# A change to a kernel

A Trainium2 kernel in raw Bass. Each change is traced through the code before it is run; then its result is given, and at the end why.

## The inputs

From the reference program:

~~~python
kernel_name = 'mk_metaformer_d1_conv_nhwc256_r4_6ef7ac'
~~~

The reference program's inputs, by name, type and shape:

~~~text
x: float32 [4, 48, 48, 64]
L0_conv_W_qkv: float32 [64, 192]
L0_conv_b_qkv: float32 [192]
L0_conv_W_proj: float32 [64, 64]
L0_conv_b_proj: float32 [64]
L0_ffn_router_w: float32 [8, 64]
L0_ffn_w1: float32 [8, 682, 64]
L0_ffn_w2: float32 [8, 64, 682]
L0_ffn_w3: float32 [8, 682, 64]
~~~

## The kernel

This version passes the check below. Parts that the changes do not touch are left out, as marked.

~~~python
from contextlib import ExitStack
import numpy as np
import concourse.bass as bass
from concourse import mybir
F32 = mybir.dt.float32
BF16 = mybir.dt.bfloat16
U32 = mybir.dt.uint32
U16 = mybir.dt.uint16
I32 = mybir.dt.int32
ALU = mybir.AluOpType
ACT = mybir.ActivationFunctionType
AX = mybir.AxisListType.X
P = 128
BATCH, SIDE, C = 4, 48, 64
HEADS, HD = 8, 8
WIN, DIL, SHIFT = 8, 2, 4
N = WIN * WIN
TOKENS = BATCH * SIDE * SIDE
TILES = TOKENS // P
PER_IMAGE = SIDE * SIDE // N
G = 4
GROUPS = TILES // G
QKV = 3 * C
E, H = 8, 682
FULL = H // P
# ... lines 26 to 39 stand in the diff
assert SUB == 3 and all(x * THIRD >> THIRD_SHIFT == x // SUB for x in range(TOKENS // P + SUB + 1))
MASKED_PER_IMAGE = PER_IMAGE // 3
MASK_TILE = BATCH * (PER_IMAGE - MASKED_PER_IMAGE) // 2
# ... lines 43 to 50 stand in the diff
B_IDENT, B_TRI, B_ONES, B_MASK = 0, 128, 256, 384
B_COLS = 448
def build(nc, x_win, x_res, w_qkv, w_proj, router, w13, w2, kf, kb, tok_id, pad_rows, out):
    ctx = ExitStack()
    with ctx:
        def sb(name, shape, dt=F32):
            return ctx.enter_context(nc.sbuf_tensor(name, shape, dt))
        def sem(name):
            return ctx.enter_context(nc.semaphore(name))
        rows_dram = nc.dram_tensor("expert_rows", (E * REGION, ROW), U32, kind="Internal").ap()
        x_all = sb("x_all", [P, TILES, C])
        res_all = sb("res_all", [P, TILES, C])
        wqkv_sb = sb("wqkv_sb", [C + 1, QKV])
        wext = sb("wext", [C + 1, 2 * P + C])
        wproj_sb = sb("wproj_sb", [C + 1, C])
        router_sb = sb("router_sb", [P, 2 * E])
# ... lines 67 to 73 stand in the diff
        pair = consts[:, K_PAIR:K_PAIR + N]
        head_mask = consts[:, K_HEADMASK:K_HEADMASK + HEADS]
# ... lines 76 to 78 left out
        ident_b = constb[:, B_IDENT:B_IDENT + P]
# ... lines 80 to 106 left out
        ln2_var = sb("ln2_var", [P, G])
        ln2_vare = sb("ln2_vare", [P, G])
# ... lines 109 to 116 stand in the diff
        top_i = sb("top_i", [P, G, E], U32)
        top_if = sb("top_if", [P, G, 2])
# ... lines 119 to 140 left out
        zero8 = sb("zero8", [P, E])
        minus_half = sb("minus_half", [P, G])
# ... lines 143 to 162 stand in the diff
        ps_log = ps[0][:, 0:G * E]
        ps_qkv = [ps[1], ps[2]]
        ps_pos = ps[1][:, QKV + C + 2 * C:QKV + C + 2 * C + G * E]
        ps_turn = ps[3][:, 0:P + N]
        ps_score = [ps[4], ps[5]]
        ps_pt = ps[6]
# ... lines 169 to 184 stand in the diff
        s_xt, s_xtc = sem("xt_ps"), sem("xt_sb")
        s_qkv, s_ropem, s_qkbd, s_vbd = sem("qkv_ps"), sem("rope_mul"), sem("qk_bd_done"), sem("v_bd_done")
        s_turn, s_qktc, s_kbd = sem("turn_ps"), sem("qkt_sb"), sem("k_bd_done")
        s_score, s_max, s_sub, s_exp = sem("score_ps"), sem("max_done"), sem("sub_done"), sem("exp_done")
        s_pt, s_ptc = sem("pt_ps"), sem("pt_sb")
        s_pv, s_rden, s_att = sem("pv_ps"), sem("rden_done"), sem("att_done")
        s_ot, s_otc = sem("ot_ps"), sem("ot_sb")
        s_proj, s_t = sem("proj_ps"), sem("t_done")
# ... lines 193 to 199 stand in the diff
        s_pos, s_place, s_place2, s_slotf, s_slotu = sem("pos_ps"), sem("place"), sem("place2"), sem("slot_f"), sem("slot_u")
        s_rows, s_meta = sem("rows_done"), sem("rows_meta")
# ... lines 202 to 216 stand in the diff
            def ok(t):
# ... lines 218 to 227 stand in the diff
        def tiles_of(tg):
# ... lines 229 to 242 stand in the diff
                eng.wait_ge(s, v)
            elif v > 0:
                eng.wait_ge(s, min(v, TILES * scale))
        def hold(eng):
            eng.nop(nofuse=True)
        @block.sync
        def _(sp):
            sp.dma_start(x_all[:, 0:FIRST_TILES, :], x_win[:, 0:FIRST_TILES, :]).then_inc(x_in, 16)
            sp.dma_start(consts[:], kf).then_inc(c_in, 16)
            sp.dma_start(wqkv_sb[:], w_qkv).then_inc(w_in, 16)
            for dst, src in ((constb[:].bitcast(U16), kb), (tok_sb[:], tok_id), (pad_sb[:], pad_rows)):
                sp.dma_start(dst, src).then_inc(cb_in, 16)
            for dst, src in ((wproj_sb[:], w_proj), (router_sb[:], router)):
                sp.dma_start(dst, src).then_inc(wr_in, 16)
# ... lines 257 to 283 stand in the diff
                    sp.dma_start(out_v[:, tiles_of(tg), :], res_all[:, tiles_of(tg), :]).then_inc(s_tout, 16)
            groups(sp, body)
            sp.wait_ge(s_tile, 2)
            for e in range(E):
                at = sp.value_load(padrow_i[0:1, e:e + 1], min_val=e * REGION, max_val=e * REGION + TOKENS)
                sp.dma_start(rows_dram[bass.ds(at, SLOTS), :].rearrange("(c p) r -> p c r", p=P),
                             pad_sb[:]).then_inc(s_pad, 16)
            sp.wait_ge(s_pad, 16 * E)
            sp.wait_ge(s_scat, 16 * 2 * TILES)
            start = 0
            for e in range(E):
                end = sp.value_load(ends_i[0:1, e:e + 1], min_val=e + 1, max_val=MAX_TILES)
                with sp.Fori(start, end) as n:
# ... lines 297 to 311 stand in the diff
            pe.wait_ge(c_in, 16)
            pe.wait_ge(wext_s, 3)
            pe.wait_ge(w_in, 16)
            pe.wait_ge(init_s, 4)
            def step(b, j, ok, masked):
                s = b + j
                t, par = s - LAG_PV, (j - LAG_PV) % 2
                if ok(t):
# ... lines 320 to 323 left out
                    for pr in range(4):
                        for w in range(2):
                            mm = pe.matmul(ps_pv[w * N:(w + 1) * N, pr * 18:(pr + 1) * 18],
# ... lines 327 to 330 left out
                if ok(t):
                    after(pe, s_exp, t, 0)
                    after(pe, s_ptc, t, 1)
                    for pr in range(4):
                        mm = pe.transpose(ps_pt[:, pr * P:(pr + 1) * P], probs[:, par, 2 * pr:2 * pr + 2, :], ident)
# ... lines 336 to 347 left out
                if ok(t):
# ... lines 349 to 351 left out
                    mm = pe.matmul(ps_score[par][:, :], qkt[:, par, 0:P], k_bd[:, par, :, :], start=True, stop=not masked)
                    if masked:
                        mm = pe.matmul(ps_score[par][:, :], ident_b, mask_b.unsqueeze(1).to_broadcast([P, HEADS, N]), start=False, stop=True)
# ... lines 355 to 368 left out
                if j == 1 and ok(tg):
# ... lines 370 to 372 left out
                    for m in range(2):
                        mm = pe.transpose(ps_xn2t[:, m * P:(m + 1) * P], xn2[:, 2 * m:2 * m + 2, :], ident)
                    mm.then_inc(s_x2t, G)
                if j == 2 and ok(tg):
# ... lines 377 to 379 left out
                    for m in range(2):
                        mm = pe.matmul(ps_log[:, m * 2 * E:(m + 1) * 2 * E], xn2_t[:, m, :], router_sb[:], start=True, stop=True)
# ... lines 382 to 393 left out
                if ok(t):
# ... lines 395 to 400 left out
                    for w in range(2):
                        mm = pe.matmul(ps_qkv[par][:, 2 * P + w * C:2 * P + (w + 1) * C],
# ... lines 403 to 406 left out
                if ok(t):
# ... lines 408 to 415 left out
                    pe.transpose(ps_xt, xn[:, j, :], ident).then_inc(s_xt, 1)
            def body(b, ok, masked):
                if isinstance(b, int) and b == LAG_PROJ:
                    pe.wait_ge(wr_in, 32)
                    pe.wait_ge(cb_in, 48)
                for j in range(G):
                    step(b, j, ok, masked)
            groups(pe, body)
            pe.wait_ge(s_counted, TILES + G)
# ... lines 425 to 484 stand in the diff
        def _(act):
            act.wait_ge(c_in, 16)
            act.wait_ge(init_s, 4)
            def step(b, j, ok, masked):
                s = b + j
                t, par = s - LAG_OT, (j - LAG_OT) % 2
                if ok(t):
                    after(act, s_ot, t, 0)
                    after(act, s_proj, t, 2)
                    act.activation(att_t[0:C, par, :], ps_ot, ACT.Copy).then_inc(s_otc, 1)
                t, par = s - LAG_PT, (j - LAG_PT) % 2
                if ok(t):
                    after(act, s_pt, t, 0)
                    after(act, s_pv, t, 2)
                    act.activation(pt[:, par, :, :], ps_pt[:, :], ACT.Copy).then_inc(s_ptc, 1)
                t, par = s - LAG_V, (j - LAG_V) % 2
                if ok(t):
# ... lines 502 to 506 left out
                    v = ps_qkv[par][:, 2 * P:2 * P + 2 * C].rearrange("p (w a d) -> p w a d", w=2, d=2 * HD)
                    for h in range(2):
# ... lines 509 to 518 stand in the diff
                    after(act, s_score, t, 2)
                    after(act, s_kbd, t, 2)
                    act.activation(qkt[:, par, :], ps_turn, ACT.Copy).then_inc(s_qktc, 1)
                tg = b - 3 * G
                if j == 1 and ok(tg):
                    after(act, s_x2t, tg, -(G - 1))
                    act.activation(xn2_t[:].rearrange("p a d -> p (a d)"), ps_xn2t, ACT.Copy).then_inc(s_x2tc, G)
                if j == 2 and ok(tg):
                    after(act, s_log, tg, -(G - 1))
                    after(act, s_idx, tg, 1)
                    act.activation(logits[:].rearrange("p a d -> p (a d)"), ps_log, ACT.Copy).then_inc(s_logc, G)
# ... lines 530 to 534 left out
                if ok(t):
                    after(act, s_xt, t, 0)
                    after(act, s_qkv, t, 2)
                    act.activation(xt[0:C, par, :, :].rearrange("p (w r) n -> p w r n", r=2),
                                   ps_xt.rearrange("p (w n) -> p w n", w=2).unsqueeze(2).to_broadcast([C, 2, 2, N]), ACT.Copy).then_inc(s_xtc, 1)
            def body(b, ok, masked):
                for j in range(G):
# ... lines 542 to 596 stand in the diff
            def ln1_total(tg):
                after(dve, s1mean, tg, 1)
                dve.reduce_sum(ln1_sum[:], x_all[:, tiles_of(tg), :], AX).then_inc(s1sum, G)
            def ln1_average(tg):
                after(dve, s1sum, tg, -(G - 1))
                after(dve, s1c, tg, 1)
                dve.tensor_scalar(ln1_mean[:], ln1_sum[:], 1.0 / C, None, ALU.mult).then_inc(s1mean, G)
# ... lines 604 to 624 left out
            def pick(tg):
                after(dve, s_logc, tg, -(G - 1))
                hold(dve)
                for g in range(G):
                    mm = dve.max(top[:, g, :], logits[:, g, :])
                mm.then_inc(s_max8, G)
            def pick_numbers(tg):
                after(dve, s_max8, tg, -(G - 1))
                hold(dve)
                for g in range(G):
                    mm = dve.max_index(top_i[:, g, :], top[:, g, :], logits[:, g, :])
# ... lines 636 to 680 left out
            def step(b, j, ok):
# ... lines 682 to 710 left out
                if ok(t):
                    after(dve, s_ropem, t, 0)
                    after(dve, s_turn, t, 2)
                    for w in range(2):
                        own = slice(w * N, (w + 1) * N)
                        mm = dve.tensor_tensor(qk_bd[own, par, :, w, :], rope[own, 0, :, :], rope[own, 1, :, :], ALU.add)
# ... lines 717 to 774 left out
            for w in range(2):
                for g in range(G):
                    mm = dve.tensor_copy(v_bd[:, g, w, :, 16:18], v_mask.unsqueeze(1).to_broadcast([P, 4, 2]))
# ... lines 778 to 780 left out
            src = wqkv_sb[:, 0:P].rearrange("p (g h d) -> p g h d", h=2, d=2)
            dst = wext[:, P:2 * P].rearrange("p (g h d) -> p g h d", h=2, d=2)
            dve.tensor_copy(dst[:, :, 0, :], src[:, :, 1, :])
            dve.tensor_copy(dst[:, :, 1, :], src[:, :, 0, :]).then_inc(wext_s, 1)
# ... lines 785 to 787 left out
            def body(b, ok, masked):
                if isinstance(b, int) and b == FIRST_TILES - 2 * G:
                    dve.wait_ge(rest_in, 32)
                if isinstance(b, int) and b == LAG_PROJ:
# ... lines 792 to 804 stand in the diff
            dve.wait_ge(s_tstep, 1)
            dve.tensor_scalar(til_f[:], cnt_f[:], float(SLOTS - 1), None, ALU.add).then_inc(s_tstep, 1)
            dve.tensor_tensor(padrow_f[:], cnt_f[:], region_base, ALU.add).then_inc(s_tstep, 1)
# ... lines 808 to 815 left out
            dve.tensor_scalar(til_m[:], til_f[:], float(THIRD), None, ALU.mult).then_inc(s_tstep, 1)
# ... lines 817 to 824 left out
            dve.wait_ge(s_tstep, 12)
# ... lines 826 to 865 stand in the diff
        def _(pool):
# ... lines 867 to 869 left out
            def center(x, mean, c, sq, s_mean, s_c, s_sq, s_var, s_norm, tg):
                after(pool, s_mean, tg, -(G - 1))
                after(pool, s_norm, tg, 1)
                pool.tensor_tensor(c[:], x, mean[:].unsqueeze(2).to_broadcast([P, G, C]), ALU.subtract).then_inc(s_c, G)
# ... lines 874 to 876 left out
            def scale1(tg, half):
# ... lines 878 to 883 left out
                pool.tensor_tensor(xn[:, a:a + 2, :], ln1_c[:, a:a + 2, :], ln1_rstd[:, a:a + 2].unsqueeze(2).to_broadcast([P, 2, C]), ALU.mult).then_inc(s1xn, 2)
            def scatter(tg, picks):
                for i in picks:
                    pool.indirect_dma_start(rows_dram, bass.IndirectOffsetOnAxis(ap=slot_u[:, i // 2, i % 2:i % 2 + 1], axis=0),
                                            rows[:, i // 2, i % 2, :], None).then_inc(s_scat, 16)
            def fill_meta(tg):
                after(pool, s_scat, tg, 1, 32)
# ... lines 891 to 899 stand in the diff
                after(pool, s_rows, tg, -(G - 1))
                hold(pool)
# ... lines 902 to 904 left out
            def body(b, ok, masked):
                if isinstance(b, int) and b == FIRST_TILES - 2 * G:
                    pool.wait_ge(rest_in, 32)
                if isinstance(b, int) and b == 4 * G:
                    pool.wait_ge(cb_in, 48)
                for j in range(G):
                    tg = b - 4 * G
                    if j == 1 and ok(tg):
                        fill_meta(tg)
                    if j >= 1 and ok(tg):
                        scatter(tg, ((), (0, 1), (2, 3, 4), (5, 6, 7))[j])
                    tg = b - 3 * G
                    if j == 0 and ok(tg):
                        after(pool, s2vare, tg, -(G - 1))
# ... lines 919 to 933 stand in the diff
                    if j == 2 and ok(tg):
                        scale1(tg, 0)
                    if j == 3 and ok(tg):
                        scale1(tg, 1)
                    tg = b - 2 * G
# ... lines 939 to 976 stand in the diff
    for img in range(BATCH):
        for w in range(PER_IMAGE):
            (masked if w >= PER_IMAGE - MASKED_PER_IMAGE else wins).append((img, w))
    src, dst = [], []
    for img, w in wins + masked:
        block, d = divmod(w, DIL * DIL)
        bh, bw = divmod(block, n_side)
        dh, dw = divmod(d, DIL)
        base = (img * PER_IMAGE + w) * N
        for n in range(N):
            i, j = divmod(n, WIN)
            row = (bh * WIN * DIL + i * DIL + dh + SHIFT) % SIDE
# ... lines 989 to 992 left out
def constants():
    kf = np.zeros((P, K_COLS), np.float32)
    kf[:, K_IDENT:K_IDENT + P] = np.eye(P)
    half = HD // 4
    inv = (1.0 / 10000.0 ** (np.arange(half, dtype=np.float32) / half)).astype(np.float32)
    tok = np.arange(P) % N
    for ax, pos in enumerate((tok // WIN, tok % WIN)):
        ang = pos[:, None].astype(np.float32) * inv
        for hh in range(2):
            for d in range(half):
                for head in range(HEADS):
                    col = head * HD + ax * (HD // 2) + hh * half + d
                    for which, scale in enumerate((HD ** -0.5, 1.0)):
                        kf[:, K_COS + which * C + col] = np.cos(ang[:, d]) * scale
                        kf[:, K_SIN + which * C + col] = np.sin(ang[:, d]) * scale * (1, -1)[hh == 0]
    kf[np.arange(P), K_PAIR + np.arange(P) % N] = 1
    kf[np.arange(P), K_HEADMASK + (np.arange(P) % C) // HD] = 1
    kf[np.arange(P), K_VMASK + np.arange(P) // N] = 1
    kf[:, K_IOTA:K_IOTA + E] = np.arange(E)
    kf[:, K_BASE:K_BASE + E] = np.arange(E) * REGION
    kb = np.zeros((P, B_COLS), np.float32)
    kb[:, B_IDENT:B_IDENT + P] = np.eye(P)
    kb[:, B_TRI:B_TRI + P] = np.arange(P)[:, None] < np.arange(P)[None, :]
# ... lines 1016 to 1025 stand in the diff
    x = np.asarray(x)
# ... lines 1027 to 1038 stand in the diff
        w2t[0:k, :, c, :] = w2[:, :, c * P:c * P + k].transpose(2, 0, 1)
    router = np.zeros((P, 2 * E), np.float32)
    router[0:C, 0:E] = np.asarray(L0_ffn_router_w).T
    router[C:2 * C, E:2 * E] = np.asarray(L0_ffn_router_w).T
    kf, kb, tok_id, pad = constants()
    arrays = {
# ... lines 1045 to 1051 stand in the diff
    out = nc.dram_tensor("out", (TOKENS + SLOTS, C), F32, kind="ExternalOutput").ap()
    build(nc, out=out, **args)
    r = run_bass_kernel_spmd(nc, [arrays], core_ids=[0])
    rows = np.asarray(r.results[0]["out"])
    y = np.empty((TOKENS, C), np.float32)
    y[dst] = rows[0:TOKENS]
    return y.reshape(x.shape)
~~~

## The check

Each version is built for the chip and then run in the instruction-level simulator with its race detector on. The run must end, and the outputs must be finite and agree with the reference within bounds. A version can fail by a data race, a semaphore race, a deadlock, NaN or inf, wrong values, a read of memory that it has not written, or a refusal by the build. The simulator fills memory that was never written with NaN and refuses most reads of bytes that still belong to an earlier tile.

## Change 1, to the kernel above

~~~diff
--- before.py
+++ after.py
@@ -26,14 +26,13 @@
 REST = H - FULL * P
 CHUNKS = FULL + 1
 assert CHUNKS == 6
-HALF_BLOCKS = (2 * FULL + 2) // 2
-WHALF = HALF_BLOCKS * P
+WCOLS = CHUNKS * P
+RING = 3
 SLOTS = 384
 SUB = SLOTS // P
 REGION = TOKENS + SLOTS
 MAX_TILES = 2 * TOKENS // SLOTS + E
-PARTS = 3 * C // 2
-ROW = PARTS + 2
+ROW = C + 2
 EPS_C, EPS_T = 1e-6, 1e-5
 BIG = -1.0e30
 THIRD, THIRD_SHIFT = 171, 9
@@ -43,8 +42,8 @@
 LAG_QKV, LAG_ROPE, LAG_TURN, LAG_KBD, LAG_V, LAG_SCORE, LAG_MAX, LAG_PT, LAG_PV, LAG_OT, LAG_PROJ = 1, 2, 2, 3, 3, 4, 5, 6, 7, 8, 8
 FILL_GROUPS = 5
 DRAIN_GROUPS = 4
-LAST_SPLIT = FILL_GROUPS + E - 1
-assert (LAST_SPLIT + 1) * G == MASK_TILE + LAG_SCORE
+LAST_UNMASKED = FILL_GROUPS + E - 1
+assert (LAST_UNMASKED + 1) * G == MASK_TILE + LAG_SCORE
 FIRST_TILES = 5 * G
 K_IDENT, K_COS, K_SIN, K_PAIR, K_HEADMASK, K_VMASK, K_IOTA, K_BASE = 0, 128, 256, 384, 448, 456, 458, 466
 K_COLS = 474
@@ -67,7 +66,7 @@
         w2_sb = sb("w2_sb", [P, E, CHUNKS, C])
         consts = sb("consts", [P, K_COLS])
         constb = sb("constb", [P, B_COLS], BF16)
-        tok_sb = sb("tok_sb", [P, TILES], U32)
+        tok_sb = sb("tok_sb", [P, TILES])
         pad_sb = sb("pad_sb", [P, SUB, ROW], U32)
         ident = consts[:, K_IDENT:K_IDENT + P]
         cos_sin = consts[:, K_COS:K_COS + 2 * P]
@@ -109,8 +108,7 @@
         ln2_rstd = sb("ln2_rstd", [P, G])
         xn2 = sb("xn2", [P, G, C])
         xn2_t = sb("xn2_t", [P, 2, P])
-        split_r = sb("split_r", [P, G, C])
-        parts = sb("parts", [P, G, 3, C], BF16)
+        xkeep = sb("xkeep", [P, G, C])
         rows = sb("rows", [P, G, 2, ROW], U32)
         logits = sb("logits", [P, G, E])
         top = sb("top", [P, G, E])
@@ -143,20 +141,19 @@
         ends_i = sb("ends_i", [P, E], I32)
         padrow_f = sb("padrow_f", [P, E])
         padrow_i = sb("padrow_i", [P, E], I32)
-        wraw = sb("wraw", [P, WHALF])
-        wparts = sb("wparts", [P, 3, WHALF], BF16)
-        wsp = sb("wsp", [P, E, 2, 3, WHALF], BF16)
-        xin = sb("xin", [P, SUB, ROW], U32)
-        meta = sb("meta", [P, SUB, 2], U32)
-        meta_next = sb("meta_next", [P, SUB, 2], U32)
-        xs = sb("xs", [P, 2, SLOTS], BF16)
-        gate_h = sb("gate_h", [P, 2, SLOTS])
-        hid = sb("hid", [P, 3, SLOTS])
+        w13_sb = sb("w13_sb", [P, E, CHUNKS, P])
+        xin = sb("xin", [P, SUB, C + ROW], U32)
+        meta = sb("meta", [P, SUB, 2])
+        meta_next = sb("meta_next", [P, SUB, 2])
+        token = sb("token", [P, SUB], U32)
+        xs = sb("xs", [P, SLOTS])
+        gate_h = sb("gate_h", [P, RING, SLOTS])
+        hid = sb("hid", [P, CHUNKS, SLOTS])
         y_t = sb("y_t", [P, SLOTS])
         y_a = sb("y_a", [P, SUB, C])
-        y_b = sb("y_b", [P, SUB, C])
         y_out = sb("y_out", [P, SUB, C])
-        ps = [ctx.enter_context(nc.psum_tensor(f"bank{i}", [P, 512], F32)) for i in range(8)]
+        banks = ctx.enter_context(nc.psum_tensor("bank", [P, 8, 512], F32))
+        ps = [banks[:, i, :] for i in range(8)]
         ps_xt = ps[0][0:C, 0:P]
         ps_ot = ps[0][0:C, P:2 * P]
         ps_xn2t = ps[0][:, 2 * P:4 * P]
@@ -169,16 +166,17 @@
         ps_pv = ps[7][:, 0:72]
         ps_proj = ps[7][:, 128:128 + C]
         ps_cnt = ps[7][:, 320:320 + E]
-        ps_x = [ps[0][:, :].bitcast(BF16), ps[7][:, :].bitcast(BF16)]
-        ps_h = [ps[1][:, 0:SLOTS], ps[2][:, 0:SLOTS]]
-        ps_g = [ps[3][:, 0:SLOTS], ps[4][:, 0:SLOTS]]
-        ps_y = ps[5][:, 0:SLOTS]
+        ps_h = [ps[2 * r][:, 0:SLOTS] for r in range(RING)]
+        ps_g = [ps[2 * r + 1][:, 0:SLOTS] for r in range(RING)]
+        rest = banks[:, 2 * (FULL % RING):2 * (FULL % RING) + 2, 0:SLOTS // 2]
+        ps_x = ps[6][:, 0:SLOTS]
         ps_yt = ps[6][:, 0:SLOTS]
+        ps_y = ps[7][:, 0:SLOTS]
         c_in, cb_in = sem("float_consts_in"), sem("other_consts_in")
         x_in, res_in, rest_in = sem("first_x_in"), sem("first_residual_in"), sem("rest_in")
         s_half = sem("minus_half_set")
         s_dummy = sem("dummy_rows_stored")
-        w_in, wr_in, w2_in = sem("w_qkv_in"), sem("w_proj_and_router_in"), sem("w2_in")
+        w_in, wr_in, we_in = sem("w_qkv_in"), sem("w_proj_and_router_in"), sem("expert_weights_in")
         init_s = sem("init_done")
         wext_s = sem("wext_done")
         s1sum, s1mean, s1c, s1sq, s1var, s1vare, s1rstd, s1xn = [sem("ln1_" + n) for n in ("sum", "mean", "c", "sq", "var", "vare", "rstd", "xn")]
@@ -193,7 +191,7 @@
         s_tout = sem("t_stored")
         s2sum, s2mean, s2c, s2sq, s2var, s2vare, s2rstd, s2xn = [sem("ln2_" + n) for n in ("sum", "mean", "c", "sq", "var", "vare", "rstd", "xn")]
         s_x2t, s_x2tc, s_log, s_logc = sem("xn2t_ps"), sem("xn2t_sb"), sem("logits_ps"), sem("logits_sb")
-        s_hi, s_rest, s_mid, s_lo = sem("high_part"), sem("rest_of_high"), sem("middle_part"), sem("low_part")
+        s_keep = sem("xn2_kept")
         s_max8, s_idx, s_idxf, s_topd, s_tope = sem("max8"), sem("idx8"), sem("idx_f"), sem("top_d"), sem("top_e")
         s_z, s_gden, s_grec, s_gates = sem("z_two"), sem("gate_den"), sem("gate_rec"), sem("gates_done")
         s_chosen, s_members, s_gsum, s_counted, s_tstep = sem("chosen_done"), sem("members_done"), sem("group_sum"), sem("counted_done"), sem("tile_count_step")
@@ -202,15 +200,12 @@
         s_scat = sem("rows_scattered")
         s_pad = sem("pads_stored")
         s_cnt, s_tile = sem("count_ps"), sem("tile_counts")
-        s_wraw, s_wstack, s_wfree = sem("wraw_in"), sem("w_stacked"), sem("wparts_free")
-        s_whi, s_wrest, s_wmid, s_wlo = sem("w_high"), sem("w_rest_of_high"), sem("w_middle"), sem("w_low")
-        s_xin, s_x2, s_xs = sem("xin_in"), sem("x_ps"), [sem("xs_middle_high_sb"), sem("xs_high_low_sb")]
-        s_h, s_g, s_silu, s_hid, s_yc = sem("h_ps"), sem("g_ps"), sem("silu_done"), sem("hid_done"), sem("y_chunk")
-        s_ytsb, s_yt = sem("yt_sb"), sem("yt_ps")
-        s_yb, s_yout, s_added = sem("y_b"), sem("y_out_done"), sem("y_added")
-        s_tailmeta, s_nextmeta = sem("tail_meta"), sem("next_meta")
-        w13_rows = w13.rearrange("e p f -> (e p) f")
-        wsp_flat = wsp[:].rearrange("p e h i f -> p (e h i f)")
+        s_xin, s_x2, s_xs = sem("xin_in"), sem("x_ps"), sem("xs_sb")
+        s_h, s_silu, s_hid = sem("h_and_g_ps"), sem("silu_done"), sem("hid_done")
+        s_yc, s_ytsb, s_yt, s_ya = sem("y_ps"), sem("yt_sb"), sem("yt_ps"), sem("y_even_half")
+        s_yout = [sem(f"y_out_{c}") for c in range(SUB)]
+        s_added = [sem(f"y_added_{c}") for c in range(SUB)]
+        s_meta, s_meta_next = sem("meta_of_tail"), sem("meta_of_next")
         out_v = out[0:TOKENS, :].rearrange("(t p) c -> p t c", p=P)
         block = ctx.enter_context(nc.Block())
         def groups(eng, body):
@@ -218,10 +213,9 @@
                 return not isinstance(t, int) or 0 <= t < TILES
             for g in range(FILL_GROUPS):
                 body(g * G, ok, False)
-            with eng.Fori(FILL_GROUPS * G, LAST_SPLIT * G, G) as b:
+            with eng.Fori(FILL_GROUPS * G, (LAST_UNMASKED + 1) * G, G) as b:
                 body(b, ok, False)
-            body(LAST_SPLIT * G, ok, False)
-            with eng.Fori((LAST_SPLIT + 1) * G, TILES - G, G) as b:
+            with eng.Fori((LAST_UNMASKED + 1) * G, TILES - G, G) as b:
                 body(b, ok, True)
             for g in range(GROUPS - 1, GROUPS + DRAIN_GROUPS):
                 body(g * G, ok, True)
@@ -229,14 +223,6 @@
             if isinstance(tg, int):
                 return bass.ds(tg, G)
             return bass.ds(nc.s_assert_within(tg, 0, TILES - G, skip_runtime_bounds_check_because="the loops step through whole groups"), G)
-        def split_group(b, masked):
-            if not masked and (not isinstance(b, int) or b == LAST_SPLIT * G):
-                return b - FILL_GROUPS * G
-            return None
-        def within(v, last):
-            if isinstance(v, int):
-                return v
-            return nc.s_assert_within(v, 0, last, skip_runtime_bounds_check_because="the first loop has a group for every expert but the last")
         def after(eng, s, t, back, scale=1):
             v = (t - back + 1) * scale if scale != 1 else t - back + 1
             if not isinstance(v, int):
@@ -257,27 +243,11 @@
             sp.dma_start(res_all[:, 0:FIRST_TILES, :], x_res[:, 0:FIRST_TILES, :]).then_inc(res_in, 16)
             sp.dma_start(x_all[:, FIRST_TILES:, :], x_win[:, FIRST_TILES:, :]).then_inc(rest_in, 16)
             sp.dma_start(res_all[:, FIRST_TILES:, :], x_res[:, FIRST_TILES:, :]).then_inc(rest_in, 16)
-            sp.dma_start(w2_sb[:], w2).then_inc(w2_in, 16)
-            sp.dma_start(wraw[:], w13[0]).then_inc(s_wraw, 16)
+            sp.dma_start(w2_sb[:], w2).then_inc(we_in, 16)
+            sp.dma_start(w13_sb[:], w13).then_inc(we_in, 16)
             sp.wait_ge(x_in, 16)
             sp.dma_start(out[TOKENS:TOKENS + SLOTS, :].rearrange("(c p) d -> p c d", p=P), x_all[:, 0:SUB, :]).then_inc(s_dummy, 16)
-            sp.nop(nofuse=True).then_inc(s_wfree, G)
             def body(b, ok, masked):
-                wt = split_group(b, masked)
-                if wt is not None:
-                    sp.wait_ge(s_wlo, wt + G)
-                    for half in range(2):
-                        src = wparts[half * C:(half + 1) * C, :, :]
-                        at = within(wt * (2 * 3 * WHALF // G) + half * 3 * WHALF, E * 2 * 3 * WHALF - 3 * WHALF)
-                        lower = wsp_flat[C:2 * C, bass.ds(at, 3 * WHALF)].rearrange("p (i f) -> p i f", i=3)
-                        sp.dma_start(wsp_flat[0:C, bass.ds(at, 3 * WHALF)], src.rearrange("p i f -> p (i f)")).then_inc(s_wstack, 16)
-                        sp.dma_start(lower[:, 0:1, :], src[:, 1:2, :]).then_inc(s_wstack, 16)
-                        sp.dma_start(lower[:, 1:3, :], src[:, 0:1, :].to_broadcast([C, 2, WHALF])).then_inc(s_wstack, 16)
-                    if not isinstance(b, int):
-                        row = within(wt * (P // G) + P, (E - 1) * P)
-                        sp.dma_start(wraw[:], w13_rows[bass.ds(row, P), :]).then_inc(s_wraw, 16)
-                        sp.wait_ge(s_wstack, wt * (6 * 16 // G) + 6 * 16)
-                        sp.nop(nofuse=True).then_inc(s_wfree, G)
                 tg = b - 2 * G
                 if ok(tg):
                     after(sp, s_t, tg, -(G - 1))
@@ -297,15 +267,18 @@
                     row0 = nc.s_assert_within((n - start) * SLOTS + e * REGION, e * REGION, e * REGION + TOKENS,
                                               skip_runtime_bounds_check_because="an expert's tiles hold at most all tokens")
                     sp.wait_ge(s_x2, n + 1)
-                    sp.wait_ge(s_nextmeta, n + 1)
-                    sp.dma_start(xin[:], rows_dram[bass.ds(row0, SLOTS), :].rearrange("(c p) r -> p c r", p=P)).then_inc(s_xin, 16)
+                    sp.wait_ge(s_meta_next, n + 1)
+                    tile_rows = rows_dram[bass.ds(row0, SLOTS), :].rearrange("(c p) r -> p c r", p=P)
+                    sp.dma_start(xin[:, :, 0:C], tile_rows[:, :, 0:C]).then_inc(s_xin, 16)
+                    sp.dma_start(xin[:, :, C:C + ROW], tile_rows).then_inc(s_xin, 16)
                 start = end
             sp.wait_ge(s_x2, start + 1)
-            sp.wait_ge(s_nextmeta, start + 1)
-            sp.dma_start(xin[:], pad_sb[:]).then_inc(s_xin, 16)
+            sp.wait_ge(s_meta_next, start + 1)
+            sp.dma_start(xin[:, :, 0:C], pad_sb[:, :, 0:C]).then_inc(s_xin, 16)
+            sp.dma_start(xin[:, :, C:C + ROW], pad_sb[:]).then_inc(s_xin, 16)
             sp.wait_ge(s_tout, 16 * GROUPS)
-            sp.wait_ge(s_dummy, 16)
-            sp.wait_ge(s_added, (start + 1) * (16 * SUB))
+            for c in range(SUB):
+                sp.wait_ge(s_added[c], start * 16 + 32)
             hold(sp)
         @block.tensor
         def _(pe):
@@ -425,60 +398,58 @@
             after(pe, s_place, TILES - 1, 0)
             pe.matmul(ps_cnt, ones_b, counted[:], start=True, stop=True).then_inc(s_cnt, 1)
             def turn_rows(n):
-                pe.wait_ge(s_xin, (n + 1) * 16)
-                for k in range(2):
-                    for c in range(SUB):
-                        mm = pe.transpose(ps_x[k][:, c * P:(c + 1) * P], xin[:, c, 0:PARTS].bitcast(BF16)[:, k * C:(k + 2) * C], ident_b)
+                pe.wait_ge(s_xin, (n + 1) * 32)
+                if not isinstance(n, int):
+                    pe.wait_ge(s_yout[SUB - 1], n + 1)
+                hold(pe)
+                for c in range(SUB):
+                    mm = pe.transpose(ps_x[:, c * P:(c + 1) * P],
+                                      xin[:, c, 0:2 * C].bitcast(F32), ident)
                 mm.then_inc(s_x2, 1)
             def hidden(n, e, c):
                 q = n * CHUNKS + c
                 if c == 0:
-                    pe.wait_ge(s_xs[0], n + 1)
+                    pe.wait_ge(s_xs, n + 1)
                 pe.wait_ge(s_hid, q + 1)
-                for which in range(1 if c == FULL else 2):
-                    dst = (ps_h, ps_g)[which][c % 2][:, :]
-                    half, block = divmod(2 * c + which, HALF_BLOCKS)
-                    for part in range(3):
-                        if c == 0 and which == 0 and part == 2:
-                            pe.wait_ge(s_xs[1], n + 1)
-                        mm = pe.matmul(dst, wsp[:, e, half, part, block * P:(block + 1) * P], xs[:, part // 2, :],
-                                       start=(part == 0), stop=(part == 2))
-                    mm.then_inc((s_h, s_g)[which], 1)
-            def down(n, e, c):
-                pe.wait_ge(s_hid, n * CHUNKS + (c + 3))
-                if c == 0:
-                    pe.wait_ge(s_ytsb, n + 1)
-                half = c % 2
-                mm = pe.matmul(ps_y[half * C:(half + 1) * C, :], w2_sb[:, e, c, :], hid[:, c % 3, :],
-                               start=(c < 2), stop=(c >= CHUNKS - 2))
+                hold(pe)
+                if c < FULL:
+                    pe.matmul(ps_h[c % RING], w13_sb[0:C, e, c, :], xs[0:C, :], start=True, stop=True)
+                    pe.matmul(ps_g[c % RING], w13_sb[C:2 * C, e, c, :], xs[C:2 * C, :], start=True, stop=True).then_inc(s_h, 1)
+                else:
+                    half = SLOTS // 2
+                    pe.matmul(ps_h[c % RING][:, 0:half], w13_sb[0:C, e, c, :], xs[0:C, 0:half], start=True, stop=True)
+                    pe.matmul(ps_g[c % RING][:, 0:half], w13_sb[C:2 * C, e, c, :], xs[C:2 * C, half:], start=True, stop=True).then_inc(s_h, 1)
+            def down(n, e, pair_no):
+                pe.wait_ge(s_hid, n * CHUNKS + (RING + 2 * pair_no + 2))
+                hold(pe)
+                for half in range(2):
+                    c = 2 * pair_no + half
+                    mm = pe.matmul(ps_y[half * C:(half + 1) * C, :], w2_sb[:, e, c, :], hid[:, c, :],
+                                   start=(c < 2), stop=(c >= CHUNKS - 2))
                 mm.then_inc(s_yc, 1)
             def turn_y(k):
                 pe.wait_ge(s_ytsb, k + 1)
-                pe.wait_ge(s_yb, k + 1)
+                hold(pe)
                 for c in range(SUB):
                     mm = pe.transpose(ps_yt[:, c * P:(c + 1) * P], y_t[:, c * P:(c + 1) * P], ident)
                 mm.then_inc(s_yt, 1)
-            pe.wait_ge(s_wstack, 6 * 16 * E)
-            pe.wait_ge(w2_in, 16)
+            pe.wait_ge(we_in, 32)
             turn_rows(0)
             start = 0
             for e in range(E):
                 end = pe.value_load(ends_i[0:1, e:e + 1], min_val=e + 1, max_val=MAX_TILES)
                 with pe.Fori(start, end) as n:
                     hidden(n, e, 0)
+                    hidden(n, e, 1)
                     turn_y(n)
-                    hidden(n, e, 1)
                     hidden(n, e, 2)
+                    hidden(n, e, 3)
                     down(n, e, 0)
-                    hidden(n, e, 3)
-                    down(n, e, 1)
                     hidden(n, e, 4)
                     hidden(n, e, 5)
+                    turn_rows(n + 1)
+                    down(n, e, 1)
                     down(n, e, 2)
-                    turn_rows(n + 1)
-                    down(n, e, 3)
-                    down(n, e, 4)
-                    down(n, e, 5)
                 start = end
             turn_y(start)
         @block.scalar
@@ -509,10 +480,6 @@
                         mm = act.activation(v_bd[:, (j - LAG_V) % G, :, :, h * HD:(h + 1) * HD], v[:, :, :, h * HD:(h + 1) * HD],
                                             ACT.Copy, scale=v_mask[:, h:h + 1])
                     mm.then_inc(s_vbd, 1)
-                wt = split_group(b, masked)
-                if j == 3 and wt is not None:
-                    act.wait_ge(s_wrest, wt + G)
-                    act.activation(wparts[:, 1, :], wraw[:], ACT.Copy).then_inc(s_wmid, G)
                 t, par = s - LAG_TURN, (j - LAG_TURN) % 2
                 if ok(t):
                     after(act, s_turn, t, 0)
@@ -542,55 +509,50 @@
                     step(b, j, ok, masked)
                     tg = b - 4 * G
                     if j == 0 and ok(tg):
-                        after(act, s_lo, tg, -(G - 1))
+                        after(act, s_keep, tg, -(G - 1))
                         after(act, s_scat, tg, 1, 32)
                         for k in range(2):
-                            mm = act.activation(rows[:, :, k, 0:PARTS].bitcast(BF16), parts[:].rearrange("p g i d -> p g (i d)"), ACT.Copy)
+                            mm = act.activation(rows[:, :, k, 0:C].bitcast(F32), xkeep[:], ACT.Copy)
                         mm.then_inc(s_rows, G)
                     tg = b - 3 * G
                     if j == 1 and ok(tg):
                         after(act, s2xn, tg, -(G - 1))
                         after(act, s_rows, tg, 1)
-                        act.activation(parts[:, :, 1, :], xn2[:], ACT.Copy).then_inc(s_hi, G)
-                    if j == 2 and ok(tg):
-                        after(act, s_rest, tg, -(G - 1))
-                        act.activation(parts[:, :, 0, :], split_r[:], ACT.Copy).then_inc(s_mid, G)
+                        act.activation(xkeep[:], xn2[:], ACT.Copy).then_inc(s_keep, G)
                     if j == 3 and ok(tg):
                         after(act, s_topd, tg, -(G - 1))
                         after(act, s_z, tg, 1)
                         after(act, s_gates, tg, 1)
                         act.activation(top_e[:], top_d[:], ACT.Exp).then_inc(s_tope, G)
-                    wt = split_group(b, masked)
-                    if j == 1 and wt is not None:
-                        act.wait_ge(s_wraw, wt * (16 // G) + 16)
-                        act.wait_ge(s_wfree, wt + G)
-                        act.activation(wparts[:, 0, :], wraw[:], ACT.Copy).then_inc(s_whi, G)
             groups(act, body)
             act.activation(gate_h[:, 0, 0:E], ident[:, 0:E], ACT.Silu)
             def copy_rows(n):
                 act.wait_ge(s_x2, n + 2)
-                act.activation(xs[:, 0, :], ps_x[0][:, 0:SLOTS], ACT.Copy).then_inc(s_xs[0], 1)
+                act.activation(xs[:], ps_x, ACT.Copy).then_inc(s_xs, 1)
             copy_rows(0)
             start = 0
             for e in range(E):
                 end = act.value_load(ends_i[0:1, e:e + 1], min_val=e + 1, max_val=MAX_TILES)
                 with act.Fori(start, end) as n:
                     for c in range(CHUNKS):
-                        q = n * CHUNKS + c
-                        act.wait_ge(s_h, q + 1)
-                        act.wait_ge(s_hid, q + 1)
-                        rows_c = P if c < FULL else C
-                        act.activation(gate_h[0:rows_c, c % 2, :], ps_h[c % 2][0:rows_c, :], ACT.Silu).then_inc(s_silu, 1)
+                        act.wait_ge(s_h, n * CHUNKS + (c + 1))
+                        hold(act)
+                        if c < FULL:
+                            mm = act.activation(gate_h[:, c % RING, :], ps_h[c % RING], ACT.Silu)
+                        else:
+                            mm = act.activation(gate_h[0:C, c % RING, :].rearrange("p (a t) -> p a t", a=2), rest[0:C], ACT.Silu)
+                        mm.then_inc(s_silu, 1)
                     copy_rows(n + 1)
-                    act.wait_ge(s_yc, n * CHUNKS + (CHUNKS + 3))
-                    act.wait_ge(s_yt, n + 1)
-                    act.activation(y_t[:], ps_y[:, :], ACT.Copy).then_inc(s_ytsb, 1)
+                    act.wait_ge(s_yc, (n + 1) * (CHUNKS // 2))
+                    hold(act)
+                    act.activation(y_t[:], ps_y, ACT.Copy).then_inc(s_ytsb, 1)
                 start = end
         @block.vector
         def _(dve):
             dve.memset(xt[C:C + 1, :, :, :], 1.0).then_inc(init_s, 1)
             dve.memset(att_t[C:C + 1, :, :], 1.0).then_inc(init_s, 1)
             dve.memset(y_t[:], 0.0).then_inc(s_ytsb, 1)
+            dve.memset(hid[C:2 * C, FULL, :], 0.0)
             dve.memset(qk_bd[:], 0.0).then_inc(init_s, 1)
             dve.memset(zero8[:], 0.0).then_inc(s_tile, 1)
             dve.memset(counted[:], 0.0).then_inc(s_counted, G)
@@ -792,13 +754,6 @@
                     dve.wait_ge(res_in, 16)
                 for j in range(G):
                     step(b, j, ok)
-                    wt = split_group(b, masked)
-                    if j == 2 and wt is not None:
-                        dve.wait_ge(s_whi, wt + G)
-                        dve.tensor_tensor(wraw[:], wraw[:], wparts[:, 0, :], ALU.subtract).then_inc(s_wrest, G)
-                    if j == 3 and wt is not None:
-                        dve.wait_ge(s_wmid, wt + G)
-                        dve.tensor_tensor(wparts[:, 2, :], wraw[:], wparts[:, 1, :], ALU.subtract).then_inc(s_wlo, G)
             groups(dve, body)
             dve.wait_ge(s_cnt, 1)
             dve.tensor_copy(cnt_f[:], ps_cnt).then_inc(s_tstep, 1)
@@ -826,40 +781,55 @@
             dve.tensor_tensor_scan(ends_f[:], til_m[:], zero8[:], 0.0, ALU.add, ALU.add).then_inc(s_tstep, 1)
             dve.wait_ge(s_tstep, 13)
             dve.tensor_copy(ends_i[:], ends_f[:]).then_inc(s_tile, 1)
-            dve.engine_nop().then_inc(s_hid, 2)
+            dve.engine_nop().then_inc(s_hid, RING)
             dve.engine_nop().then_inc(s_x2, 1)
-            dve.engine_nop().then_inc(s_yb, 1)
-            dve.engine_nop().then_inc(s_yout, 1)
-            dve.engine_nop().then_inc(s_nextmeta, 1)
-            def copy_rows(n):
-                dve.wait_ge(s_x2, n + 2)
-                dve.tensor_copy(xs[:, 1, :], ps_x[1][:, 0:SLOTS]).then_inc(s_xs[1], 1)
+            dve.engine_nop().then_inc(s_meta_next, 1)
+            dve.tensor_copy(meta[:], pad_sb[:, :, C:ROW].bitcast(F32)).then_inc(s_meta, 1)
+            dve.memset(y_out[:], 0.0)
+            for c in range(SUB):
+                dve.tensor_copy(token[:, c:c + 1], pad_sb[:, c, ROW - 1:ROW].bitcast(F32)).then_inc(s_yout[c], 1)
             def tail(k):
                 dve.wait_ge(s_yt, k + 1)
-                dve.wait_ge(s_tailmeta, k + 1)
-                dve.wait_ge(s_yout, k + 1)
-                y4 = ps_yt[:, :].rearrange("p (c h d) -> p c h d", h=2, d=C)
-                gate = meta[:].bitcast(F32)[:, :, 0:1].to_broadcast([P, SUB, C])
-                dve.tensor_tensor(y_a[:], y4[:, :, 0, :], gate, ALU.mult)
-                dve.tensor_tensor(y_b[:], y4[:, :, 1, :], gate, ALU.mult).then_inc(s_yb, 1)
-            copy_rows(0)
+                dve.wait_ge(s_meta, k + 1)
+                hold(dve)
+                y4 = ps_yt.rearrange("p (c h d) -> p c h d", h=2, d=C)
+                gate = meta[:, :, 0:1]
+                dve.tensor_tensor(y_a[:], y4[:, :, 0, :], gate.to_broadcast([P, SUB, C]), ALU.mult).then_inc(s_ya, 1)
+                dve.wait_ge(s_ya, k + 1)
+                for c in range(SUB):
+                    dve.wait_ge(s_added[c], (k + 1) * 16)
+                    hold(dve)
+                    dve.tensor_copy(token[:, c:c + 1], meta[:, c, 1:2])
+                    dve.scalar_tensor_tensor(out=y_out[:, c, :], in0=y4[:, c, 1, :], scalar=gate[:, c, :], in1=y_a[:, c, :],
+                                             op0=ALU.mult, op1=ALU.add).then_inc(s_yout[c], 1)
+            def keep_meta(n):
+                dve.wait_ge(s_xin, (n + 1) * 32)
+                hold(dve)
+                dve.tensor_copy(meta_next[:], xin[:, :, 2 * C:C + ROW].bitcast(F32)).then_inc(s_meta_next, 1)
+            def shift_meta(n):
+                dve.wait_ge(s_meta_next, n + 2)
+                hold(dve)
+                dve.tensor_copy(meta[:], meta_next[:]).then_inc(s_meta, 1)
+            keep_meta(0)
+            dve.wait_ge(s_tile, 2)
             start = 0
             for e in range(E):
                 end = dve.value_load(ends_i[0:1, e:e + 1], min_val=e + 1, max_val=MAX_TILES)
                 with dve.Fori(start, end) as n:
                     for c in range(CHUNKS):
-                        q = n * CHUNKS + c
-                        dve.wait_ge(s_silu, q + 1)
+                        dve.wait_ge(s_silu, n * CHUNKS + (c + 1))
+                        hold(dve)
                         if c < FULL:
-                            dve.wait_ge(s_g, n * FULL + (c + 1))
-                        dve.wait_ge(s_yc, q + 1)
-                        if c < FULL:
-                            dve.tensor_tensor(hid[:, c % 3, :], gate_h[:, c % 2, :], ps_g[c % 2][:, :], ALU.mult).then_inc(s_hid, 1)
+                            mm = dve.tensor_tensor(hid[:, c, :], gate_h[:, c % RING, :], ps_g[c % RING], ALU.mult)
                         else:
-                            dve.tensor_tensor(hid[0:C, c % 3, :], gate_h[0:C, c % 2, :], ps_h[c % 2][C:2 * C, :], ALU.mult).then_inc(s_hid, 1)
-                        if c == 0:
+                            mm = dve.tensor_tensor(hid[0:C, c, :].rearrange("p (a t) -> p a t", a=2),
+                                                   gate_h[0:C, c % RING, :].rearrange("p (a t) -> p a t", a=2), rest[C:2 * C], ALU.mult)
+                        mm.then_inc(s_hid, 1)
+                        if c == 1:
                             tail(n)
-                    copy_rows(n + 1)
+                        if c == 3:
+                            shift_meta(n)
+                            keep_meta(n + 1)
                 start = end
             tail(start)
         @block.gpsimd
@@ -891,9 +861,9 @@
                 after(pool, s_gates, tg, -(G - 1))
                 after(pool, s_slotf, tg, -(G - 1))
                 hold(pool)
-                m = rows[:, :, :, PARTS:ROW]
+                m = rows[:, :, :, C:ROW]
                 pool.tensor_copy(m.bitcast(F32)[:, :, :, 0], gates[:])
-                pool.tensor_copy(m[:, :, :, 1], tok_sb[:, tiles_of(tg)].unsqueeze(2).to_broadcast([P, G, 2])).then_inc(s_meta, G)
+                pool.tensor_copy(m.bitcast(F32)[:, :, :, 1], tok_sb[:, tiles_of(tg)].unsqueeze(2).to_broadcast([P, G, 2])).then_inc(s_meta, G)
                 pool.tensor_copy(slot_u[:], slot_f[:]).then_inc(s_slotu, G)
                 after(pool, s_slotu, tg, -(G - 1))
                 after(pool, s_meta, tg, -(G - 1))
@@ -919,15 +889,8 @@
                         pool.tensor_tensor(ln2_rstd[:], ln2_vare[:], minus_half[:], ALU.pow).then_inc(s2rstd, G)
                         after(pool, s2rstd, tg, -(G - 1))
                         after(pool, s_x2t, tg, 1)
-                        after(pool, s_rest, tg, 1)
+                        after(pool, s_keep, tg, 1)
                         pool.tensor_tensor(xn2[:], ln2_c[:], ln2_rstd[:].unsqueeze(2).to_broadcast([P, G, C]), ALU.mult).then_inc(s2xn, G)
-                    if j == 2 and ok(tg):
-                        after(pool, s_hi, tg, -(G - 1))
-                        after(pool, s_lo, tg, 1)
-                        pool.tensor_tensor(split_r[:], xn2[:], parts[:, :, 1, :], ALU.subtract).then_inc(s_rest, G)
-                    if j == 3 and ok(tg):
-                        after(pool, s_mid, tg, -(G - 1))
-                        pool.tensor_tensor(parts[:, :, 2, :], split_r[:], parts[:, :, 0, :], ALU.subtract).then_inc(s_lo, G)
                     tg = b + G
                     if j == 1 and ok(tg):
                         center(x_all[:, tiles_of(tg), :], ln1_mean, ln1_c, ln1_sq, s1mean, s1c, s1sq, s1var, s1xn, tg)
@@ -939,38 +902,28 @@
                     if j == 3 and ok(tg):
                         center(res_all[:, tiles_of(tg), :], ln2_mean, ln2_c, ln2_sq, s2mean, s2c, s2sq, s2var, s2xn, tg)
             groups(pool, body)
-            pool.engine_nop().then_inc(s_yc, 3)
             def add_rows(k):
-                pool.wait_ge(s_yb, k + 2)
-                pool.tensor_tensor(y_out[:], y_a[:], y_b[:], ALU.add).then_inc(s_yout, 1)
-                pool.wait_ge(s_yout, k + 2)
-                hold(pool)
                 for c in range(SUB):
-                    pool.indirect_dma_start(out, bass.IndirectOffsetOnAxis(ap=meta[:, c, 1:2], axis=0),
-                                            y_out[:, c, :], None, compute_op=ALU.add).then_inc(s_added, 16)
-                pool.wait_ge(s_added, (k + 1) * (16 * SUB))
-                hold(pool)
-            def keep_meta(n):
-                pool.wait_ge(s_xin, (n + 1) * 16)
-                pool.wait_ge(s_tailmeta, n + 1)
-                hold(pool)
-                pool.tensor_copy(meta_next[:], xin[:, :, PARTS:ROW]).then_inc(s_nextmeta, 1)
-            pool.tensor_copy(meta[:], pad_sb[:, :, PARTS:ROW]).then_inc(s_tailmeta, 1)
+                    pool.wait_ge(s_yout[c], k + 1)
+                    if isinstance(k, int):
+                        after(pool, s_added[c], k, 1, 16)
+                    hold(pool)
+                    pool.indirect_dma_start(out, bass.IndirectOffsetOnAxis(ap=token[:, c:c + 1], axis=0),
+                                            y_out[:, c, :], None, compute_op=ALU.add).then_inc(s_added[c], 16)
             pool.wait_ge(s_tout, 16 * GROUPS)
             pool.wait_ge(s_dummy, 16)
-            keep_meta(0)
+            add_rows(0)
+            add_rows(1)
             pool.wait_ge(s_tile, 2)
             start = 0
             for e in range(E):
                 end = pool.value_load(ends_i[0:1, e:e + 1], min_val=e + 1, max_val=MAX_TILES)
+                for c in range(SUB):
+                    pool.wait_ge(s_added[c], start * 16 + 32)
+                hold(pool)
                 with pool.Fori(start, end) as n:
-                    add_rows(n)
-                    pool.wait_ge(s_nextmeta, n + 2)
-                    hold(pool)
-                    pool.tensor_copy(meta[:], meta_next[:]).then_inc(s_tailmeta, 1)
-                    keep_meta(n + 1)
+                    add_rows(n + 2)
                 start = end
-            add_rows(start)
 def window_order():
     n_side = SIDE // (WIN * DIL)
     wins, masked = [], []
@@ -1016,10 +969,10 @@
     kb[:, B_ONES:B_ONES + P] = 1
     region = np.digitize(np.arange(N) // WIN, (WIN // 2, WIN // 2 + SHIFT // DIL))
     kb[:, B_MASK:B_MASK + N] = np.where(region[tok][:, None] != region[None, :], BIG, 0)
-    tok_id = (np.arange(TILES)[None, :] * P + np.arange(P)[:, None]).astype(np.uint32)
-    pad = np.zeros((P, SUB, ROW), np.uint32)
+    tok_id = (np.arange(TILES)[None, :] * P + np.arange(P)[:, None]).astype(np.float32)
+    pad = np.zeros((P, SUB, ROW), np.float32)
     pad[:, :, ROW - 1] = TOKENS + np.arange(SUB)[None, :] * P + np.arange(P)[:, None]
-    return kf, (kb.view(np.uint32) >> 16).astype(np.uint16), tok_id, pad
+    return kf, (kb.view(np.uint32) >> 16).astype(np.uint16), tok_id, pad.view(np.uint32)
 def kernel(x, L0_conv_W_qkv, L0_conv_b_qkv, L0_conv_W_proj, L0_conv_b_proj, L0_ffn_router_w, L0_ffn_w1, L0_ffn_w2, L0_ffn_w3):
     import concourse.bacc as bacc
     from concourse.bass_utils import run_bass_kernel_spmd
@@ -1027,12 +980,11 @@
     src, dst = window_order()
     flat = x.reshape(TOKENS, C)
     w1, w2, w3 = (np.asarray(a) for a in (L0_ffn_w1, L0_ffn_w2, L0_ffn_w3))
-    w13 = np.zeros((E, C, 2 * WHALF), np.float32)
-    for c in range(FULL):
-        w13[:, :, 2 * c * P:(2 * c + 1) * P] = w1[:, c * P:(c + 1) * P, :].transpose(0, 2, 1)
-        w13[:, :, (2 * c + 1) * P:(2 * c + 2) * P] = w3[:, c * P:(c + 1) * P, :].transpose(0, 2, 1)
-    w13[:, :, 2 * FULL * P:2 * FULL * P + REST] = w1[:, FULL * P:, :].transpose(0, 2, 1)
-    w13[:, :, 2 * FULL * P + C:2 * FULL * P + C + REST] = w3[:, FULL * P:, :].transpose(0, 2, 1)
+    w13 = np.zeros((2, C, E, CHUNKS, P), np.float32)
+    for which, w in enumerate((w1, w3)):
+        for c in range(FULL):
+            w13[which, :, :, c, :] = w[:, c * P:(c + 1) * P, :].transpose(2, 0, 1)
+        w13[:, :, :, FULL, which * C:which * C + REST] = w[:, FULL * P:, :].transpose(2, 0, 1)
     w2t = np.zeros((P, E, CHUNKS, C), np.float32)
     for c in range(CHUNKS):
         k = min(P, H - c * P)
@@ -1045,7 +997,7 @@
         "x_win": flat[src].reshape(TILES, P, C).transpose(1, 0, 2).copy(), "x_res": flat[dst].reshape(TILES, P, C).transpose(1, 0, 2).copy(),
         "w_qkv": np.concatenate([np.asarray(L0_conv_W_qkv), np.asarray(L0_conv_b_qkv)[None, :]], 0),
         "w_proj": np.concatenate([np.asarray(L0_conv_W_proj), np.asarray(L0_conv_b_proj)[None, :]], 0),
-        "router": router, "w13": w13.reshape(E, C, 2, WHALF).transpose(0, 2, 1, 3).reshape(E, P, WHALF), "w2": w2t, "kf": kf, "kb": kb, "tok_id": tok_id, "pad_rows": pad,
+        "router": router, "w13": w13.reshape(P, E, CHUNKS, P), "w2": w2t, "kf": kf, "kb": kb, "tok_id": tok_id, "pad_rows": pad,
     }
     nc = bacc.Bacc("TRN2", target_bir_lowering=False, num_devices=1)
     args = {n: nc.dram_tensor(n, a.shape, mybir.dt.from_np(a.dtype), kind="ExternalInput").ap() for n, a in arrays.items()}
~~~

### Trace

**Step 1, hunks in order.**
- Constants: `WCOLS`, `RING = 3`, `ROW = C + 2` (66). `LAST_SPLIT` becomes `LAST_UNMASKED`.
- Buffers: `tok_sb` turns F32. `split_r`/`parts` become `xkeep`. `wsp` and its staging become `w13_sb`. New or reshaped are `xin` [P,3,130], `token`, `xs`, `gate_h`, `hid`. One PSUM tensor `banks` replaces eight.
- PSUM views: h/g on banks 0 to 5, `ps_x` and `ps_yt` on 6, `ps_y` on 7, `rest` over two banks.
- Semaphores: `we_in`, `s_keep`, per-chunk `s_yout`/`s_added`, and `s_meta, s_meta_next`.
- `groups`: the split body is folded into the first loop.
- SP: weight splitting removed, two `xin` loads per tile, new end waits.
- PE, ACT, DVE: a new expert pipeline; meta handling moves to DVE.
- Pool: float token in `fill_meta`, the part splitting goes, `add_rows` becomes DMA only.
- Host: `tok_id`, `pad` and `w13` layouts.

**Step 2, group loops.** `PER_IMAGE` is 36 and 12 windows are masked, so `MASK_TILE` = 4*24/2 = 48. `LAST_UNMASKED` = 5+8-1 = 12, and 13*4 = 52 = 48+4. The first loop runs 20..48 and the second starts at 52, so every group is visited once. SBUF shrinks: `wsp` alone held 73,728 bytes a partition, while `w13_sb` holds 24,576.

**Step 3, row format and weights.** Does `turn_rows` see x twice? `xin[:, :, 0:C]` is x, and `xin[:, :, C:C+ROW]` is x, gate, token. Columns 0..127 transpose to xs with x in both halves, and 128:130 is what `keep_meta` reads. In chunk 5 the weight has w1 in output rows 0..41 and w3 in 64..105, on both partition halves. The first matmul covers tokens 0..191 into bank 4 and the second covers 192..383 into bank 5. `rest` starts at bank 2*(5%3) = 4, so the halves line up. The upper half of `hid` chunk 5 is zeroed by `dve.memset(hid[C:2 * C, FULL, :], 0.0)`.

**Step 4, h/g ring.** `hidden` waits `s_hid >= q+1` with 3 given by the nop, so chunk q-3 has been consumed before its banks are rewritten. The two matmuls use row tiles 0 and 64 but separate banks, which the Trainium skill's PSUM page requires. The increment sits on the second; the skill's TensorE page says matmuls complete in program order, so it covers the first. Chunk 5 is read by DVE only after `s_silu`. `hid[:, c]` for tile n+1 is written only after `hidden(n+1, ...)`, which follows `down(n, 2)` on PE.

**Step 5, bank 6 and bank 7.** Can `turn_rows(n+1)` overwrite `ps_yt` while tail(n) reads it? It waits `s_yout[2] >= n+2`; one initial increment plus tails 0..n gives exactly n+2. `turn_y(n+1)` follows `hidden(n+1, 0)`, which waits `s_xs >= n+2`, so ACT has copied `ps_x`. For `ps_y`, `turn_y(n+1)` waits `s_ytsb >= n+2` before any `down(n+1, ...)`.

**Step 6, xin.** SP loads tile n after `s_x2 >= n+1` (the nop plus turn_rows 0..n-1) and `s_meta_next >= n+1` (the nop plus keep_meta 0..n-1). Both readers of the former tile are done. `keep_meta(n+1)` at c==3 needs tile n+1, which SP loads after turn_rows(n), so no cycle appears.

**Step 7, accumulation into out.** `s_yout[c]` starts at 1; tail(k) brings it to k+2, and add_rows(k) waits k+1. tail(k) waits `s_added[c] >= (k+1)*16`, so `token` and `y_out` are free. add_rows(0) and add_rows(1) both touch dummy rows, and the second waits 16. At each expert boundary pool waits `start*16+32`, meaning adds 0..start+1, so two experts' adds of one token never overlap. SP's final wait has the same total, start+2 adds. These counts terminate.

**Step 8, s_meta.** Who else uses the name? An unchanged line has `s_rows, s_meta = sem("rows_done"), sem("rows_meta")`. The added line further down has `s_meta, s_meta_next = sem("meta_of_tail"), sem("meta_of_next")`. It rebinds `s_meta` in the same function before any engine body runs. So pool's `.then_inc(s_meta, G)` in `fill_meta`, and its `after(pool, s_meta, tg, -(G - 1))`, now work on `meta_of_tail`. DVE also increments and waits on that semaphore. The former version used the distinct name `s_tailmeta`.

**Step 9, the values.** `TILES` is 72. Pool adds 4 per group, reaching 72 at tg = 68, and waits 72 there (68+3+1). DVE adds 1 after `dve.tensor_copy(meta[:], pad_sb...)`, then 1 per `shift_meta`. Its tail(k) waits only k+1, and k is at most 56. Pool's 72 alone meets every one of these waits, so they no longer stand for the copy into `meta`.

**Step 10, is DVE's first increment ordered with pool's last wait?** DVE reaches it after `dve.wait_ge(s_cnt, 1)` and thirteen `s_tstep` steps. `s_cnt` comes from PE after `s_counted` and `after(pe, s_place, TILES - 1, 0)`. None of the printed waits there refers to `s_rows`, `s_meta` or `s_slotu`, nor to the last scatter. Pool's fill_meta(68) runs in the last drain body, b = 84, after gates and slot_f. Pool may therefore be before, at or past its wait for 72 when DVE's +1 lands. By arithmetic 68+1 is 69, so the wait is not opened early. Still, an increment from another engine is unordered with a wait on that semaphore.

**Step 11, the consequence on meta.** For later tiles, shift_meta(n) is followed by hid chunk 4, and hidden(n+1, 1) waits for that chunk, so `s_yt` orders the read anyway. For tail(0), hidden(0, 0) and hidden(0, 1) need only the nop's count, issued before the meta copy. Only the vacuous `s_meta >= 1` was meant to cover it. On silicon many DVE instructions lie between, so stale data is unlikely and values would probably come out right.

**Step 12, remaining places.** `scalar_tensor_tensor` has one PSUM tensor, one SBUF tensor and a [P,1] scalar, which is legal. `pad_sb` on DVE is covered through PE's `cb_in` wait, which precedes `s_cnt`. `y_a` is guarded by `s_ya`. `xkeep` is protected by `s_keep` and `s_rows`.

**Step 13, weighing.** The pipeline's counts, banks and shapes hold. The single fault is the reused name `s_meta`: one semaphore is incremented by pool and DVE, with pool's wait for 72 unordered against DVE's increment and DVE's waits met by pool's increments. The forecast is a report of a semaphore race; a data race on `meta` at tail(0) is the lesser possibility.

Verdict before the run: it fails with a semaphore race (chance of passing: 10 in 100).

### Result

The version failed with a data race.

~~~text
RaceCondition: Single-core race (core 0)
READ(meta) without proper synchronization with prior op WRITE(meta) which is DVE instruction #1225, but this READ is only synchronized with DVE instructions through #1224.
Prior Instruction I-5607 : DVE TensorCopy out=[dt.float32@meta_set:[[6, 128], [1, 6]]] in=[dt.float32@pad_sb_set+64:[[198, 128], [66, 3], [1, 2]]]  update:S[meta_of_tail]++1
Current Instruction I-5647 : DVE TensorTensor out=[dt.float32@y_a_set:[[192, 128], [1, 192]]] in=[dt.float32@bank_set+3072:[[4096, 128], [128, 3], [1, 64]], dt.float32@meta_set:[[6, 128], [2, 3], [0, 64]]] op=AluOpType.mult  update:S[y_even_half]++1
~~~

## Trying a fix

Steps 8, 9 and 11 found it: #1225, I-5607, copies `pad_sb` into `meta`; I-5647 is tail(0)'s multiply. Pool's increments of the rebound `s_meta` (`meta_of_tail`) make its wait vacuous. The tail semaphore needs its own name, at the binding and all three DVE uses.

~~~diff
--- before.py
+++ after.py
@@ -206,5 +206,5 @@
         s_yout = [sem(f"y_out_{c}") for c in range(SUB)]
         s_added = [sem(f"y_added_{c}") for c in range(SUB)]
-        s_meta, s_meta_next = sem("meta_of_tail"), sem("meta_of_next")
+        s_tailmeta, s_meta_next = sem("meta_of_tail"), sem("meta_of_next")
         out_v = out[0:TOKENS, :].rearrange("(t p) c -> p t c", p=P)
         block = ctx.enter_context(nc.Block())
@@ -785,5 +785,5 @@
             dve.engine_nop().then_inc(s_x2, 1)
             dve.engine_nop().then_inc(s_meta_next, 1)
-            dve.tensor_copy(meta[:], pad_sb[:, :, C:ROW].bitcast(F32)).then_inc(s_meta, 1)
+            dve.tensor_copy(meta[:], pad_sb[:, :, C:ROW].bitcast(F32)).then_inc(s_tailmeta, 1)
             dve.memset(y_out[:], 0.0)
             for c in range(SUB):
@@ -791,5 +791,5 @@
             def tail(k):
                 dve.wait_ge(s_yt, k + 1)
-                dve.wait_ge(s_meta, k + 1)
+                dve.wait_ge(s_tailmeta, k + 1)
                 hold(dve)
                 y4 = ps_yt.rearrange("p (c h d) -> p c h d", h=2, d=C)
@@ -810,5 +810,5 @@
                 dve.wait_ge(s_meta_next, n + 2)
                 hold(dve)
-                dve.tensor_copy(meta[:], meta_next[:]).then_inc(s_meta, 1)
+                dve.tensor_copy(meta[:], meta_next[:]).then_inc(s_tailmeta, 1)
             keep_meta(0)
             dve.wait_ge(s_tile, 2)
~~~

Only DVE now counts `s_tailmeta`: one for the pad copy, then one per `shift_meta`, so tail(k)'s wait for k+1 needs exactly the latest write. Pool's `fill_meta` gets `rows_meta` back, where its own counts reach 72. No semaphore or buffer is added. The remaining risk is a later fault in the expert pipeline that the first report hid; recounting its `s_yout`, `s_added`, `s_xin` and `s_meta_next` totals shows none. Chance of passing: 87 in 100.

The patched version failed with a data race.

~~~text
RaceCondition: Single-core race (core 0)
WRITE(meta) without proper synchronization with prior op READ(meta) which is DVE instruction #1234, but this WRITE is only synchronized with DVE instructions through #1233.
Prior Instruction I-5653 : DVE TensorCopy out=[dt.uint32@token_set:[[3, 128], [1, 1]]] in=[dt.float32@meta_set+1:[[6, 128], [1, 1]]] 
Current Instruction I-5677 : DVE TensorCopy out=[dt.float32@meta_set:[[6, 128], [1, 6]]] in=[dt.float32@meta_next_set:[[6, 128], [1, 6]]]  update:S[meta_of_tail]++1
~~~

### A second try, on top of the first

The first fault is gone; a second one now shows that it hid. In tail(0), #1234 (I-5653) copies `meta[:, 0, 1:2]` into `token`; I-5677 is `shift_meta(0)` overwriting `meta`. The wait for `s_ya` covers #1233, the multiply. `s_meta_next` covers only `keep_meta(0)`, and DVE program order is not counted as synchronization. The change moved the copy to DVE without a completion wait. `s_yout[SUB - 1]` starts at 1 and reaches n+2 with tail(n)'s last `scalar_tensor_tensor`, after every `meta` read, so `shift_meta(n)` must wait for that. The same slip follows at once: `keep_meta(n + 1)` overwrites `meta_next` while `shift_meta(n)` may still read it. Its copy makes `s_tailmeta` n+2, so `keep_meta(n)` needs n+1, as before the change.

~~~diff
--- before.py
+++ after.py
@@ -805,8 +805,10 @@
             def keep_meta(n):
                 dve.wait_ge(s_xin, (n + 1) * 32)
+                dve.wait_ge(s_tailmeta, n + 1)
                 hold(dve)
                 dve.tensor_copy(meta_next[:], xin[:, :, 2 * C:C + ROW].bitcast(F32)).then_inc(s_meta_next, 1)
             def shift_meta(n):
                 dve.wait_ge(s_meta_next, n + 2)
+                dve.wait_ge(s_yout[SUB - 1], n + 2)
                 hold(dve)
                 dve.tensor_copy(meta[:], meta_next[:]).then_inc(s_tailmeta, 1)
~~~

Both waits name work that DVE has already issued, tail(n) at c==1 and `shift_meta(n)` just before, so neither can deadlock. `keep_meta(0)` is met by the pad copy's increment. The overwrite of `y_a` is already ordered through `turn_rows` and `s_yt`, and those of `token` and `y_out` through `s_added`. What remains is a hidden fault in the scattered adds or the values, which the run has not reached. Chance of passing: 82 in 100.

The patched version passed the check.

The run confirms that both reported races on `meta` are gone and that the outputs agree; the patched version was not run on a chip. The patch cures the faults: `s_tailmeta` counts DVE's copies alone, and two waits order the overwrites. No part of the change is undone. No run tested the wait in `keep_meta` alone, so its need is not proven.

## Why change 1 failed

A wait covers a write only if an increment that is needed to meet it is the write's own or is ordered after the write. With Pool's 72 landed before SP's `sp.wait_ge(s_scat, 16 * 2 * TILES)` lets the first `xin` load go, none of DVE's was.

The second run adds the rule for overwrites: the check wants a wait or an explicit drain between an earlier DVE read and a later DVE write too. Before the change Pool did both copies. `add_rows` waited for `s_yb` and `s_added` ahead of the copy into `meta`, and `pool.wait_ge(s_tailmeta, n + 1)` stood ahead of the one into `meta_next`.

The Trainium skill's VectorE page agrees that a same-engine read after a write needs a semaphore, but measured that one intervening DVE op removes the staleness. Several stand before tail(0)'s read, so there likely only the checker objects. Nor does any run show that a chip would go wrong at the two overwrites.

The trace in hindsight. Steps 8, 9 and 11 reach the first fault; step 13 ranks it wrongly, as "the lesser possibility" beneath step 10's unordered increment. By step 10's own arithmetic 68+1 is 69, so that increment cannot open Pool's wait for 72. The vacuous wait is certain: SP's wait for all scatters puts Pool's 72 increments ahead of the first `xin` load, and step 11 had found nothing else covering the copy. Step 11 let chip timing soften this, although the check asks for ordering.

No run reported step 10's semaphore race. The patched version no longer shares the semaphore.

No step asked what orders `shift_meta(n)` behind the reads of `meta` in `tail(n)`, which the second run reported, or `keep_meta(n + 1)` behind the read of `meta_next`. Step 6 checked only `xin`. The patched version has a wait for each. Step 13's sentence that the reused name is the single fault is therefore false.

To carry over. When a change binds a semaphore to a name already in use, count the old user's increments against every new wait; where they alone always meet a wait, the write that it was meant to cover is unordered unless something else orders it. When copies move to another engine, list the waits that stood before each overwrite and find what replaces them.
